# A change to a kernel

A Trainium2 kernel in raw Bass. Each change is traced through the code before it is run; then its result is given, and at the end why.

## The inputs

From the reference program:

~~~python
kernel_name = 'mk_lm_tower_d1_tok_ids2048_r4_351864'
~~~

The reference program's inputs, by name, type and shape:

~~~text
x: int32 [1, 2048]
L0_tok_emb_table: float32 [128, 512]
L0_tok_norm_weight: float32 [512]
L0_tok_proj_weight: float32 [512, 512]
L0_attn_Wq: float32 [16, 512, 32]
L0_attn_bq: float32 [16, 32]
L0_attn_Wk: float32 [16, 512, 32]
L0_attn_bk: float32 [16, 32]
L0_attn_Wv: float32 [16, 512, 32]
L0_attn_bv: float32 [16, 32]
L0_attn_Wo: float32 [512, 512]
L0_attn_bo: float32 [512]
L0_ffn_gate_w: float32 [512, 8]
L0_ffn_up_w: float32 [512, 2048]
L0_ffn_down_w: float32 [2048, 512]
L0_ffn_expert_weight: float32 [512, 512]
L0_ffn_ln_gamma: float32 [512]
L0_ffn_ln_beta: float32 [512]
~~~

## The kernel

This version passes the check below. Parts that the changes do not touch are left out, as marked.

~~~python
import concourse.bass as bass
from concourse import mybir
from contextlib import ExitStack
F32 = mybir.dt.float32
F16 = mybir.dt.float16
I32 = mybir.dt.int32
ALU = mybir.AluOpType
ACT = mybir.ActivationFunctionType
AX = mybir.AxisListType
ABSMAX = bass.bass_isa.ReduceOp.absmax
P = 128
SEQ = 2048
DM = 512
KC = DM // P
HEADS = 16
HD = DM // HEADS
INTER = 2048
IC = INTER // P
NEXP = 8
GT = 512
GROUPS = SEQ // GT
TILES = GT // P
HQ = HEADS // 4
UNITS = HQ * TILES
UBUF = 4
RING = 3
EXPERT_BANK = (0, 1, 0, 0)
# ... lines 28 to 34 stand in the diff
EPS_LN = 1e-5
def tower(nc, ids_col, emb, norm_w, proj_t, wq, wk, wv, bq, bk, bv, wo, bo, up, down, expert, gate, gamma, beta, out):
    ctx = ExitStack()
    with ctx:
        def sb(name, shape, dt):
# ... lines 40 to 42 left out
        wo_hl = sb("wo_hl", [P, 2, KC, DM], F16)
        up_hl = sb("up_hl", [P, 2, KC, INTER], F16)
        ex_hl = sb("ex_hl", [P, 2, KC, DM], F16)
        dn_hl = sb("dn_hl", [P, 2, IC, DM], F16)
        gt_hl = sb("gt_hl", [P, 2, KC, NEXP], F16)
        sc_hl = sb("sc_hl", [P, 2, HEADS, P], F16)
        tk_hl = sb("tk_hl", [P, 2, DM], F16)
        oht = sb("oht", [P, SEQ], F16)
        lnc = sb("lnc", [P, SEQ // P, P], F32)
        val = sb("val", [P, DM], F32)
        prob = sb("prob", [P, UBUF, 4, P], F32)
        probT = sb("probT", [P, 2, 4, GT], F32)
        yt_hl = sb("yt_hl", [P, 2, HQ, GT], F16)
# ... lines 56 to 69 left out
        raww = yt_hl[:, :, :, :].rearrange("p a k n -> p (a k n)").bitcast(F32).rearrange("p (k n) -> p k n", k=KC)
        rawe = probT[:, 1]
        probT0 = probT[:, 0].rearrange("p h t -> p (h t)").rearrange("p (b h t) -> p b h t", b=UBUF, h=4)
        wflat = dn_hl[:, :, :, :].rearrange("p a k n -> p (a k n)").bitcast(F32).rearrange("p (w k n) -> p w k n", w=4, k=KC)
        pj_sb, wq_sb, wk_sb, wv_sb = (wflat[:, i] for i in range(4))
# ... lines 75 to 77 left out
        bv_sb = exf[:, 3072:4096].bitcast(F32)
# ... lines 79 to 82 left out
        colT = pflat[:, 2 * DM:3 * DM].rearrange("p (k v) -> p k v", k=KC)
        kT = pflat[:, 3 * DM:4 * DM].rearrange("p (k v) -> p k v", k=KC)
        tok = sb("tok", [P, DM], F32)
        sflat = sc_hl[:, :, :, :].rearrange("p a h v -> p (a h v)").bitcast(F32)
        bo_sb = sflat[:, 0:DM]
# ... lines 88 to 99 left out
        rawg = sb("rawg", [P, KC, NEXP], F32)
# ... lines 101 to 103 left out
        mx = sb("mx", [P, 8], F32)
        am = sb("am", [P, 8], F32)
        p2 = sb("p2", [P, 8], F32)
        inv = sb("inv", [P, 8], F32)
        scl = sb("scl", [P, 8], F32)
# ... lines 109 to 118 left out
        rsum = sb("rsum", [P, UBUF, 4], F32)
        rinv = sb("rinv", [P, UBUF, 4], F32)
# ... lines 121 to 127 left out
        rsy = sb("rsy", [P, TILES], F32)
        top8 = sb("top8", [P, TILES, 8], F32)
        rout = sb("rout", [P, TILES], F32)
        nbias = sb("nbias", [P, TILES], F32)
        SC, TK, VL, WO, EX, GA, UP, DN = range(8)
# ... lines 133 to 138 stand in the diff
        s_ohr, s_cnt, s_lnraw, s_unseen, s_lnc = (sem(n) for n in ("s_ohr", "s_cnt", "s_lnraw", "s_unseen", "s_lnc"))
        s_var0, s_rs0, s_row, s_rowT, s_colT, s_proj, s_psb = (sem(n) for n in (
            "s_var0", "s_rs0", "s_row", "s_rowT", "s_colT", "s_proj", "s_psb"))
        s_qkv, s_qk, s_tab, s_ohT, s_oht = sem("s_qkv"), sem("s_qk"), sem("s_tab"), sem("s_ohT"), sem("s_oht")
        s_tsum, s_upsc, s_dnsc, s_vsum, s_ssq, s_ams, s_ssw, s_amw = (sem(n) for n in ("s_tsum", "s_upsc", "s_dnsc", "s_vsum", "s_ssq", "s_ams", "s_ssw", "s_amw"))
        s_mx, s_am, s_scl = sem("s_mx"), sem("s_am"), sem("s_scl")
        s_hi, s_lo, s_val = sem("s_hi"), sem("s_lo"), sem("s_val")
        s_whi, s_wlo, s_uphi, s_uplo, s_dnhi, s_dnlo = (sem(n) for n in (
            "s_whi", "s_wlo", "s_uphi", "s_uplo", "s_dnhi", "s_dnlo"))
        s_scored, s_added, s_max, s_exp, s_rec, s_norm, s_trn, s_pt = (sem(n) for n in (
            "s_scored", "s_added", "s_max", "s_exp", "s_rec", "s_norm", "s_trn", "s_pt"))
        s_pv, s_yh, s_yl = sem("s_pv"), sem("s_yh"), sem("s_yl")
        s_tg, s_wo, s_tokr, s_h1, s_bn, s_agg, s_ve, s_rs, s_x, s_xt, s_xh, s_xl, s_h1b = (sem(n) for n in (
            "s_tg", "s_wo", "s_tokr", "s_h1", "s_bn", "s_agg", "s_ve", "s_rs", "s_x", "s_xt", "s_xh", "s_xl", "s_h1b"))
# ... lines 153 to 157 left out
        def need(eng, s, value):
            if isinstance(value, int) and value <= 0:
                return
            eng.wait_ge(s, value)
# ... lines 162 to 165 left out
        def _(sp):
            for b in range(2):
                sp.sem_inc(s_out[b], 16)
            def load(dst, src, name):
                sp.dma_start(dst, src).then_inc(ld[name], 16)
            load(row, emb, "emb")
            load(idc[:, :].bitcast(I32), ids_col, "idc")
            load(nrm, norm_w.partition_broadcast(P), "nw")
            load(pj_sb, proj_t.rearrange("(k p) n -> p k n", p=P), "proj")
# ... lines 175 to 186 stand in the diff
            load(rawe, expert.rearrange("(k p) n -> p k n", p=P), "ex")
            load(rawg[:, :, :], gate.rearrange("(k p) n -> p k n", p=P), "gate")
            load(rawd[:, :].rearrange("p (k n) -> p k n", k=IC), down.rearrange("(k p) n -> p k n", p=P), "dn")
            sp.wait_ge(s_dnlo, 4)
            load(gam, gamma.partition_broadcast(P), "gam")
            load(bet, beta.partition_broadcast(P), "gam")
# ... lines 193 to 196 left out
            with sp.Fori(0, GROUPS) as g:
                store(g)
            for b in range(2):
                sp.wait_ge(s_out[b], 16 * (GROUPS * TILES // 2 + 1))
        @block.gpsimd
        def _(pool):
# ... lines 203 to 218 left out
            def all_largest(dst, src, n):
                pool.wait_ge(s_mx, n)
                nc.gpsimd.partition_all_reduce(dst, src, P, ABSMAX).then_inc(s_am, 1)
# ... lines 222 to 225 left out
            pool.wait_ge(s_ohr, 1)
            tiles = [ohr[:, 4 * b:4 * b + 4, :].rearrange("p j v -> p (j v)") for b in range(3)]
            nc.gpsimd.tensor_tensor(ohr_sum[:, 0], tiles[0], tiles[1], ALU.add).then_inc(s_tsum, 1)
            pool.wait_ge(s_tsum, 1)
            nc.gpsimd.tensor_tensor(ohr_sum[:, 1], ohr_sum[:, 0], tiles[2], ALU.add).then_inc(s_tsum, 1)
# ... lines 231 to 237 stand in the diff
                if k >= UP_SCALED:
                    nc.gpsimd.tensor_tensor(raw, raw, scl[:, UP:UP + 1].broadcast_to([P, INTER]), ALU.mult).then_inc(s_upsc, 1)
# ... lines 240 to 252 stand in the diff
                rsqrt(rsx[:, j:j + 1], vex[:, j:j + 1], 1).then_inc(s_rs, 1)
            row_norm(0, 0)
            pool.wait_ge(s_ssq, 4)
            nc.gpsimd.partition_all_reduce(ams[:, :], ssq[:, :], P, ABSMAX).then_inc(s_ams, 1)
            pool.wait_ge(s_ams, 1)
            nc.gpsimd.tensor_tensor(ams[:, 0:2], ams[:, 0:2], ams[:, 2:4], ALU.add).then_inc(s_ams, 1)
            pool.wait_ge(s_ams, 2)
            nc.gpsimd.tensor_tensor(ams[:, 0:1], ams[:, 0:1], ams[:, 1:2], ALU.add).then_inc(s_ams, 1)
            pool.wait_ge(s_ams, 3)
            nc.gpsimd.tensor_tensor(am[:, DN:DN + 1], ams[:, 0:1], root[:, 0:1], ALU.pow).then_inc(s_am, 1)
            def down_low(k):
                raw = rawd[:, k * 2048:(k + 1) * 2048]
                pool.wait_ge(s_dnhi, k + 1)
                if k >= DN_SCALED:
                    nc.gpsimd.tensor_tensor(raw, raw, scl[:, DN:DN + 1].broadcast_to([P, INTER]), ALU.mult).then_inc(s_dnsc, 1)
                    pool.wait_ge(s_dnsc, k - DN_SCALED + 1)
# ... lines 269 to 280 left out
            def row_plus_beta(j, g):
                nc.gpsimd.tensor_tensor(h1b[:, j], h1[:, j], bet, ALU.add).then_inc(s_h1b, 1)
            def finish(j, g):
                pool.wait_ge(s_zn, g * TILES + j + 1)
                nc.gpsimd.tensor_tensor(y[:, j], y[:, j], gam, ALU.mult).then_inc(s_zg, 1)
                pool.wait_ge(s_zg, g * TILES + j + 1)
                pool.wait_ge(s_out[j % 2], g * (8 * TILES) + (j // 2 + 1) * 16)
                nc.gpsimd.tensor_tensor(fin[:, j % 2], y[:, j], h1b[:, j], ALU.add).then_inc(s_fin, 1)
            pool.wait_ge(ld["gam"], 32)
            pool.wait_ge(s_h1, TILES)
            for j in range(TILES):
                row_plus_beta(j, 0)
            with pool.Fori(0, GROUPS - 1) as g:
# ... lines 294 to 297 left out
                nc.gpsimd.tensor_tensor(nbias[:, :], nmean[:, :], rsy[:, :], ALU.mult).then_inc(s_nb, 1)
# ... lines 299 to 302 left out
            for j in range(TILES):
                pool.wait_ge(s_vey, GROUPS + j)
                rsqrt(rsy[:, j:j + 1], vey[:, j:j + 1], 1).then_inc(s_rsy, 1)
        @block.scalar
        def _(act):
            def copy(dst, src, scale=None):
                if scale is None:
                    return nc.scalar.copy(dst, src)
                return nc.scalar.activation(dst, src, ACT.Copy, scale=scale)
            act.wait_ge(s_rowT, 1)
            copy(colT, psS[:, :]).then_inc(s_colT, 1)
            act.wait_ge(s_proj, 1)
# ... lines 315 to 321 stand in the diff
                nc.scalar.activation(unseen[:, b], lnc[:, 4 * b:4 * b + 4, :].rearrange("p j v -> p (j v)"), ACT.Relu,
                                     bias=lnb[:, 1:2], scale=-UNSEEN).then_inc(s_unseen, 1)
            ln_counts(0)
            ln_counts(1)
            for b in range(2):
                act.wait_ge(s_ohT, b + 1)
                copy(oht[:, b * 1024:(b + 1) * 1024], psU[b][:, :].bitcast(F16)).then_inc(s_oht, 1)
# ... lines 329 to 338 stand in the diff
                                     accum_out=ssw[:, n:n + 1]).then_inc(s_ssw, 1)
            def up_high(k):
                act.wait_ge(s_scl, 1)
                last = copy(up_hl[:, 0, k], rawu[:, k * INTER:(k + 1) * INTER], scl[:, UP:UP + 1])
                if k >= UP_SCALED:
                    last.then_inc(s_uphi, 1)
# ... lines 345 to 359 stand in the diff
            def expert_high():
                act.wait_ge(s_vsum, 1)
                copy(ex_hl[:, 0], rawe, scl[:, EX:EX + 1]).then_inc(s_whi, 1)
                copy(gt_hl[:, 0], rawg[:, :, :], scl[:, GA:GA + 1]).then_inc(s_whi, 1)
            def down_squares(k):
                act.wait_ge(ld["dn"], 16)
                nc.scalar.activation(dn_hl[:, 1, 4 * k:4 * k + 4].rearrange("p k n -> p (k n)"),
                                     rawd[:, k * 2048:(k + 1) * 2048], ACT.Square,
                                     accum_out=ssq[:, k:k + 1]).then_inc(s_ssq, 1)
            def exps(u, g):
                act.wait_ge(s_max, g * UNITS + u + 1)
                for h in range(4):
                    last = nc.scalar.activation(prob[:, u % UBUF, h, :], prob[:, u % UBUF, h, :], ACT.Exp,
                                                bias=nmax[:, u % UBUF, h:h + 1], accum_out=rsum[:, u % UBUF, h:h + 1])
# ... lines 374 to 380 stand in the diff
                copy(yt_hl[:, 0, :, j * P:(j + 1) * P], (psT, psY[3])[j % 2][:, :].rearrange("p (q t) -> p q t", q=HQ)).then_inc(s_yh, 1)
            def evac_probs(u, g):
                q, j = u // TILES, u % TILES
                ps = psT
                act.wait_ge(s_trn, g * UNITS + u + 1)
                if q >= 2 and j == 0:
                    act.wait_ge(s_pv, g * HQ + q - 1)
                copy(probT[:, q % 2, :, j * P:(j + 1) * P],
                     ps[:, :].rearrange("p (h t) -> p h t", h=4)).then_inc(s_pt, 1)
            def evac_y(q, g):
                act.wait_ge(s_pv, g * HQ + q + 1)
                copy(yt_hl[:, 0, q], psT[:, :]).then_inc(s_yh, 1)
            def token_rows(j, g, ps=psS):
                act.wait_ge(s_tg, g * TILES + j + 1)
                if j >= 2:
                    act.wait_ge(s_h1, g * TILES + j - 1)
                copy(tokr[:, j % 2], ps[:, :], inv[:, TK:TK + 1]).then_inc(s_tokr, 1)
            def split_x(j, g, ps):
                act.wait_ge(s_xt, g * TILES + j + 1)
                copy(xt_hl[:, 0, :, j * P:(j + 1) * P],
                     ps[:, :].rearrange("p (k t) -> p k t", k=KC)).then_inc(s_xh, 1)
            def square(i, g):
# ... lines 403 to 408 left out
                nc.scalar.activation(sqr[:, i % 2], relu[:, i % 2], ACT.Square).then_inc(s_sq, 1)
# ... lines 410 to 412 left out
                copy(sq_hl[:, i % RING, 0], sqr[:, i % 2]).then_inc(s_sh, 1)
# ... lines 414 to 416 left out
                                     bias=nbias[:, j:j + 1]).then_inc(s_zn, 1)
            exps(0, 0)
            exps(1, 0)
            for u in range(UNITS):
                if u < UNITS - 2:
# ... lines 422 to 450 stand in the diff
                for i in range(IC):
                    square(i, g)
                    if i > TILES and i % TILES == 1:
                        evac_y(i // TILES - 1, g + 1)
# ... lines 455 to 457 left out
                evac_probs(UNITS - 1, g + 1)
                evac_y(HQ - 1, g + 1)
                for j in range(3):
                    token_rows(j, g + 1)
                split_x(0, g + 1, psU[1])
                token_rows(3, g + 1)
                split_x(1, g + 1, psU[1])
# ... lines 465 to 471 left out
        def _(dve):
            chain = [0]
            def link(ins):
                chain[0] += 1
                ins.then_inc(s_dve, 1)
                dve.wait_ge(s_dve, chain[0])
            def largest(col, src, ax):
                return nc.vector.tensor_reduce(mx[:, col:col + 1], src, ax, ALU.max, apply_absolute_value=True)
# ... lines 480 to 483 left out
            def scales(a, b, n):
                dve.wait_ge(s_am, n)
                link(nc.vector.tensor_scalar(p2[:, a:b], am[:, a:b], 2.0 ** -100, 2.0 ** 100, ALU.max, ALU.min))
                link(nc.vector.tensor_scalar(p2[:, a:b].bitcast(I32), p2[:, a:b].bitcast(I32), 0x7F800000, None,
                                             ALU.bitwise_and))
                link(nc.vector.tensor_scalar(inv[:, a:b], p2[:, a:b], 2.0 ** -TOP, None, ALU.mult))
                link(nc.vector.tensor_scalar(scl[:, a:b].bitcast(I32), p2[:, a:b].bitcast(I32), 0x7F800000, None,
                                             ALU.bitwise_xor))
                link(nc.vector.tensor_scalar(scl[:, a:b], scl[:, a:b], 2.0 ** (TOP - 1), None, ALU.mult))
                nc.vector.tensor_scalar(p2[:, a:b], scl[:, a:b], 1.0, None, ALU.mult).then_inc(s_scl, 1)
            def low(dst, src, high, col, s_high, s_low, n):
                dve.wait_ge(s_high, n)
                nc.vector.scalar_tensor_tensor(dst, src, scl[:, col:col + 1], high, ALU.mult,
                                               ALU.subtract).then_inc(s_low, 1)
            dve.wait_ge(s_iota, 1)
            link(nc.vector.tensor_copy(iota_v, iota_vi))
            dve.wait_ge(ld["idc"], 16)
            wrap(idc[:, :].bitcast(I32), tmpc2[:, :], tmpc[:, :])
            dve.wait_ge(ld["emb"], 16)
            link(nc.vector.tensor_tensor_reduce(out=tok[:, :], in0=row, in1=row, scale=1.0, scalar=0.0, op0=ALU.mult,
                                                op1=ALU.add, accum_out=stat[:, 0, 3:4]))
            nc.vector.tensor_scalar(stat[:, 0, 0:1], stat[:, 0, 3:4], 1.0 / DM, EPS_RMS, ALU.mult,
                                    ALU.add).then_inc(s_var0, 1)
            dve.wait_ge(ld["nw"], 16)
            dve.wait_ge(s_rs0, 1)
            nc.vector.scalar_tensor_tensor(row, row, stat[:, 1, 0:1], nrm, ALU.mult, ALU.mult).then_inc(s_row, 1)
            nc.vector.tensor_tensor(ohr, iota_v.unsqueeze(1).broadcast_to([P, SEQ // P, P]),
                                    tmpc2[:, :].unsqueeze(2).broadcast_to([P, SEQ // P, P]), ALU.is_equal).then_inc(s_ohr, 1)
            def up_largest(k):
                dve.wait_ge(ld[f"up{k}"], 16)
# ... lines 514 to 520 left out
            nc.vector.tensor_scalar(stat[:, 0, 1:2], stat[:, 0, 3:4], 1.0 / DM, EPS_RMS, ALU.mult,
                                    ALU.add).then_inc(s_var0, 1)
# ... lines 523 to 526 left out
            nc.vector.tensor_scalar(stat[:, 0, 2:3], stat[:, 0, 5:6], EPS_LN, None, ALU.add).then_inc(s_var0, 1)
            dve.wait_ge(s_rs0, 3)
            nc.vector.tensor_scalar(row, tok[:, :], stat[:, 0, 4:5], stat[:, 1, 2:3], ALU.subtract,
                                    ALU.mult).then_inc(s_row, 1)
            dve.wait_ge(ld["bo"], 16)
# ... lines 532 to 534 left out
            def counts_done(b):
                lb = lnc[:, 4 * b:4 * b + 4, :].rearrange("p j v -> p (j v)")
                dve.wait_ge(s_unseen, b + 1)
                nc.vector.tensor_tensor(lb, lb, unseen[:, b], ALU.subtract).then_inc(s_lnc, 1)
            counts_done(0)
            dve.wait_ge(ld["bqk"], 32)
            dve.wait_ge(s_qkv, 1)
            for m in range(KC):
                last = nc.vector.tensor_scalar(qT[:, m], psU[0][:, m * P:(m + 1) * P], bqk[:, 0, m:m + 1], float(HD) ** -0.5,
                                               ALU.add, ALU.mult)
            last.then_inc(s_qk, 1)
            up_largest(2)
            dve.wait_ge(s_qkv, 2)
            for m in range(KC):
                last = nc.vector.tensor_scalar(kT[:, m], psU[1][:, m * P:(m + 1) * P], bqk[:, 1, m:m + 1], None, ALU.add)
            last.then_inc(s_qk, 1)
# ... lines 551 to 577 stand in the diff
                low(ex_hl[:, 1], rawe, ex_hl[:, 0], EX, s_whi, s_wlo, 2)
                low(gt_hl[:, 1], rawg[:, :, :], gt_hl[:, 0], GA, s_whi, s_wlo, 3)
            def undo_factors(which):
                if which == KO:
                    link(nc.vector.tensor_scalar(kap[:, KO:KO + 1], inv[:, VL:VL + 1], inv[:, WO:WO + 1], None, ALU.mult))
                    return
                link(nc.vector.tensor_scalar(kap[:, KE:KE + 1], inv[:, GA:GA + 1], inv[:, EX:EX + 1],
                                             2.0 ** (-2 * XSHIFT), ALU.mult, ALU.mult))
                link(nc.vector.tensor_scalar(kap[:, KY:KY + 1], inv[:, UP:UP + 1], 2.0 ** RSHIFT, None, ALU.mult))
                link(nc.vector.tensor_scalar(kap[:, KY:KY + 1], kap[:, KY:KY + 1], kap[:, KY:KY + 1], inv[:, DN:DN + 1],
                                             ALU.mult, ALU.mult))
            def down_high(k):
                raw = rawd[:, k * 2048:(k + 1) * 2048].rearrange("p (k n) -> p k n", k=4)
                last = nc.vector.tensor_scalar(dn_hl[:, 0, 4 * k:4 * k + 4], raw, scl[:, DN:DN + 1], None, ALU.mult)
                if k < DN_SCALED:
                    last = nc.vector.tensor_scalar(raw, raw, scl[:, DN:DN + 1], None, ALU.mult)
                last.then_inc(s_dnhi, 1)
            def carry_wait():
                nc.vector.tensor_copy(carrier[:, :], half[:, 0:1])
            def bias_and_max(u, g, ps=psS, tile=None):
                if tile is None:
                    tile = g * TILES + u % TILES
                dve.wait_ge(s_scored, g * UNITS + u + 1)
                need(dve, s_trn, g * UNITS + u + 1 - UBUF)
                nc.vector.scalar_tensor_tensor(
                    prob[:, u % UBUF], ps[:, :].rearrange("p (h v) -> p h v", h=4), inv[:, SC:SC + 1],
                    lnc[:, bass.ds(tile, 1), :].broadcast_to([P, 4, P]), ALU.mult, ALU.add).then_inc(s_added, 1)
                dve.wait_ge(s_added, g * UNITS + u + 1)
                nc.vector.tensor_reduce(nmax[:, u % UBUF], prob[:, u % UBUF], AX.X, ALU.max, negate=True).then_inc(s_max, 1)
            def normalise(u, g):
                dve.wait_ge(s_exp, g * UNITS + u + 1)
                nc.vector.reciprocal(rinv[:, u % UBUF], rsum[:, u % UBUF]).then_inc(s_rec, 1)
                dve.wait_ge(s_rec, g * UNITS + u + 1)
                nc.vector.tensor_tensor(prob[:, u % UBUF], prob[:, u % UBUF],
                                        rinv[:, u % UBUF].unsqueeze(2).broadcast_to([P, 4, P]), ALU.mult).then_inc(s_norm, 1)
            def low_y(q, g):
                dve.wait_ge(s_yh, g * HQ + q + 1)
                nc.vector.tensor_tensor(yt_hl[:, 1, q], psT[:, :], yt_hl[:, 0, q], ALU.subtract).then_inc(s_yl, 1)
            def low_y_alone(j):
                dve.wait_ge(s_yh, j + 1)
                t = slice(j * P, (j + 1) * P)
                nc.vector.tensor_tensor(yt_hl[:, 1, :, t], (psT, psY[3])[j % 2][:, :].rearrange("p (q t) -> p q t", q=HQ),
                                        yt_hl[:, 0, :, t], ALU.subtract).then_inc(s_yl, 1)
            def residual(j, g, ps=psT):
                dve.wait_ge(s_wo, g * TILES + j + 1)
                dve.wait_ge(s_tokr, g * TILES + j + 1)
                need(dve, s_h1b, g * TILES)
                nc.vector.scalar_tensor_tensor(h1[:, j], ps[:, :], kap[:, KO:KO + 1], tokr[:, j % 2], ALU.mult,
                                               ALU.add).then_inc(s_h1, 1)
                dve.wait_ge(s_h1, g * TILES + j + 1)
# ... lines 628 to 632 left out
                nc.vector.tensor_scalar(vex[:, j:j + 1], mvx[:, j, 1:2], EPS_LN, 2.0 ** (-2 * XSHIFT), ALU.add,
                                        ALU.mult).then_inc(s_ve, 1)
            def layer_norm(j, g):
                dve.wait_ge(s_rs, g * TILES + j + 1)
                if j >= 2:
                    dve.wait_ge(s_xt, g * TILES + j - 1)
                nc.vector.tensor_scalar(xrow[:, j % 2], h1[:, j], mvx[:, j, 0:1], rsx[:, j:j + 1], ALU.subtract,
                                        ALU.mult).then_inc(s_x, 1)
            def low_x(j, g, ps):
                dve.wait_ge(s_xh, g * TILES + j + 1)
                c = slice(j * P, (j + 1) * P)
                nc.vector.tensor_tensor(xt_hl[:, 1, :, c], ps[:, :].rearrange("p (k t) -> p k t", k=KC),
                                        xt_hl[:, 0, :, c], ALU.subtract).then_inc(s_xl, 1)
# ... lines 646 to 660 left out
            def expert_rows(j, g, ps=None):
# ... lines 662 to 665 left out
                nc.vector.tensor_scalar(y[:, j], (ps or psU[EXPERT_BANK[j]])[:, :], rout[:, j:j + 1], None, ALU.mult).then_inc(s_moe, 1)
            def shared_rows(j, g):
                dve.wait_ge(s_dt, g * TILES + j + 1)
                dve.wait_ge(s_moe, g * TILES + j + 1)
                nc.vector.scalar_tensor_tensor(y[:, j], psY[j][:, :], kap[:, KY:KY + 1], y[:, j], ALU.mult,
                                               ALU.add).then_inc(s_yev, 1)
                dve.wait_ge(s_yev, g * TILES + j + 1)
                nc.vector.bn_stats(bny[:, j], y[:, j]).then_inc(s_bny, 1)
            def shared_norm(g):
# ... lines 675 to 681 left out
                nc.vector.tensor_scalar(vey[:, :], mvy[:, :, 1], EPS_LN, None, ALU.add).then_inc(s_vey, 1)
            def last_rows(j, g):
                shared_rows(j, g)
                dve.wait_ge(s_bny, g * TILES + j + 1)
                link(nc.vector.bn_aggr(mvy[:, j], bny[:, j]))
                nc.vector.tensor_scalar(vey[:, j:j + 1], mvy[:, j, 1:2], EPS_LN, None, ALU.add).then_inc(s_vey, 1)
                link(nc.vector.scalar_tensor_tensor(y[:, j], y[:, j], mvy[:, j, 0:1], gam, ALU.subtract, ALU.mult))
# ... lines 689 to 691 left out
                nc.vector.scalar_tensor_tensor(fin[:, j % 2], y[:, j], rsy[:, j:j + 1], h1b[:, j], ALU.mult,
                                               ALU.add).then_inc(s_fin, 1)
            for u in range(3):
                bias_and_max(u, 0, psY[u % 2], u // HQ)
            for u in range(UNITS):
                normalise(u, 0)
                if u < UNITS - 3:
# ... lines 699 to 726 stand in the diff
            low_x(TILES - 1, 0, psU[0])
            with dve.Fori(0, GROUPS - 1) as g:
                routing(g)
                for i in range(IC):
                    if i > 0:
# ... lines 732 to 736 left out
                normalise(UNITS - 1, g + 1)
# ... lines 738 to 767 left out
        def _(pe):
            mm = nc.tensor.matmul
            def split_product(dst, stat_hl, mov_hl, n, steps, start=True, stop=True):
                for k in range(steps):
                    for a, b in ((0, 0), (0, 1), (1, 0)):
                        last = mm(dst, stat_hl(a, k), mov_hl(b, k), start=start and k == 0 and a == b,
                                  stop=stop and k == steps - 1 and a == 1)
                return last
            def counts(b, dst):
                before = [ohr[:, i, :] for i in range(4)] if b == 1 else [] if b == 0 else [
                    ohr_sum[:, b - 2, i * P:(i + 1) * P] for i in range(4)]
                for j in range(4):
                    c = slice(j * P, (j + 1) * P)
                    earlier = before + [ohr[:, 4 * b + i, :] for i in range(j)]
                    for n, rows in enumerate(earlier):
                        mm(dst[:, c], ones[:, :], rows, start=n == 0, stop=False)
                    last = mm(dst[:, c], tri[:, :], ohr[:, 4 * b + j, :], start=not earlier, stop=True)
                last.then_inc(s_cnt, 1)
            def token_columns(n):
                pe.wait_ge(s_row, n + 1)
                for k in range(KC):
                    last = nc.tensor.transpose(psS[:, k * P:(k + 1) * P], row[:, k * P:(k + 1) * P], ident[:, :])
# ... lines 790 to 792 left out
            pe.wait_ge(ld["proj"], 16)
            pe.wait_ge(s_colT, 1)
            for k in range(KC):
                last = mm(psT[:, :], colT[:, k], pj_sb[:, k], start=k == 0, stop=k == KC - 1)
            last.then_inc(s_proj, 1)
            pe.wait_ge(s_ohr, 1)
            counts(0, bank[0])
            counts(1, bank[1])
            for j in range(SEQ // P):
                c = slice((j % 8) * P, (j % 8 + 1) * P)
# ... lines 803 to 811 stand in the diff
            for i, w in enumerate((wq_sb, wk_sb)):
                pe.wait_ge(ld["wq" if i == 0 else "wk"], 16)
                for m in range(KC):
                    for k in range(KC):
# ... lines 816 to 832 stand in the diff
                              start=a == 0, stop=a == 1)
                last.then_inc(s_scored, 1)
            def score(u, g):
                q, j = u // TILES, u % TILES
                need(pe, s_added, g * UNITS + u)
                if u == 0:
                    need(pe, s_tokr, g * TILES)
                table_rows(psS, bass.ds(g * GT + j * P, P), q)
            def score_alone(u):
                j, q = u // HQ, u % HQ
                need(pe, s_added, u - 1)
                table_rows(psY[u % 2], slice(j * P, (j + 1) * P), q)
            def probs_transposed(ps, u):
                for h in range(4):
                    last = nc.tensor.transpose(ps[:, h * P:(h + 1) * P], prob[:, u % UBUF, h, :], ident[:, :])
                last.then_inc(s_trn, 1)
            def transpose_probs(u, g):
                pe.wait_ge(s_norm, g * UNITS + u + 1)
                need(pe, s_pt, g * UNITS + u)
                if u % TILES == 0 and u > 0:
                    pe.wait_ge(s_yl, g * HQ + u // TILES)
                if u == 0:
                    need(pe, s_h1, g * TILES)
# ... lines 856 to 863 stand in the diff
                    c = (4 * q + h) * HD
                    last = mm(psT[HD * h:HD * (h + 1), :], val[:, c:c + HD], probT[:, q % 2, h, :],
                              start=True, stop=True)
                last.then_inc(s_pv, 1)
            def attend_alone(u):
                j, q = u // HQ, u % HQ
                pe.wait_ge(s_pt, u + 1)
                if q == 0:
                    need(pe, s_yl, j - 1)
                for h in range(4):
                    c = (4 * q + h) * HD
                    last = mm((psT, psY[3])[j % 2][HD * h:HD * (h + 1), q * P:(q + 1) * P], val[:, c:c + HD],
# ... lines 876 to 889 stand in the diff
                    pe.wait_ge(s_added, (g + 1) * UNITS)
# ... lines 891 to 905 stand in the diff
                last.then_inc(s_xt, 1)
            def gate_logits(g):
                pe.wait_ge(s_tokr, (g + 1) * TILES)
                for j in range(TILES):
                    pe.wait_ge(s_xl, g * TILES + j + 1)
                    c = slice(j * P, (j + 1) * P)
                    last = split_product(psS[:, j * NEXP:(j + 1) * NEXP], lambda a, k: xt_hl[:, a, k, c],
                                         lambda b, k: gt_hl[:, b, k, :], NEXP, KC)
                last.then_inc(s_gate, 1)
            def up_chunk(i, g):
# ... lines 916 to 918 left out
                split_product(psU[i % 2][:, :], lambda a, k: up_hl[:, a, k, c], lambda b, k: xt_hl[:, b, k, :], GT,
                              KC).then_inc(s_up, 1)
            def down_tile(j, i, g):
                c = slice(j * P, (j + 1) * P)
                return split_product(psY[j][:, :], lambda a, k: sq_hl[:, i % RING, a, c],
                                     lambda b, k: dn_hl[:, b, i], DM, 1, start=i == 0, stop=i == IC - 1)
# ... lines 925 to 929 left out
            def expert_product(j, g, ps=None):
                if ps is not None:
                    pe.wait_ge(s_moe, g * TILES + j)
                elif j < 2:
                    pe.wait_ge(s_relu, g * IC + IC - 1 + j)
                else:
                    pe.wait_ge(s_moe, g * TILES + 2 * j - 3)
# ... lines 937 to 962 stand in the diff
            with pe.Fori(0, GROUPS - 1) as g:
                gate_logits(g)
                for i in range(IC):
                    up_chunk(i, g)
# ... lines 967 to 994 left out
            for i in range(IC):
                up_chunk(i, GROUPS - 1)
                if i == 0:
                    pe.wait_ge(s_rout, GROUPS)
# ... lines 999 to 1002 left out
            pe.wait_ge(s_sl, GROUPS * IC)
            for j in range(TILES):
                down_tile(j, IC - 1, GROUPS - 1).then_inc(s_dt, 1)
# ... lines 1006 to 1033 left out
~~~

## The check

Each version is built for the chip and then run in the instruction-level simulator with its race detector on. The run must end, and the outputs must be finite and agree with the reference within bounds. A version can fail by a data race, a semaphore race, a deadlock, NaN or inf, wrong values, a read of memory that it has not written, or a refusal by the build. The simulator fills memory that was never written with NaN and refuses most reads of bytes that still belong to an earlier tile.

## Change 1, to the kernel above

~~~diff
--- before.py
+++ after.py
@@ -28,7 +28,10 @@
 TOP = 14
 XSHIFT = 11
 RSHIFT = 17
-UP_SCALED, DN_SCALED = 2, 2
+UP_SCALED, DN_SCALED = 1, 3
+VAL_UNIT = 4
+DN_HIGH = (9, 10, 12, 13)
+DN_SQUARES = (5, 6, 8, 9)
 TINY = 1e-18
 UNSEEN = 1e28
 EPS_RMS = 1e-6
@@ -133,6 +136,7 @@
         KO, KE, KY = range(3)
         bank = [ctx.enter_context(nc.psum_tensor(f"bank{i}", [P, 512], F32)) for i in range(8)]
         psY, psU, psS, psT = bank[0:4], bank[4:6], bank[6], bank[7]
+        count_bank = bank[0:3] + [psS]
         ld = {n: sem("ld_" + n) for n in ("idc", "emb", "nw", "proj", "wq", "wk", "wv", "bqk", "bv", "bo",
                                           "wo", "up0", "up1", "up2", "up3", "gate", "ex", "dn", "gam")}
         s_iota, s_pool0, s_dve, s_act = sem("s_iota"), sem("s_pool0"), sem("s_dve"), sem("s_act")
@@ -175,12 +179,12 @@
             for k in range(2):
                 load(rawu[:, k * INTER:(k + 1) * INTER], up[k * P:(k + 1) * P, :], f"up{k}")
             load(wq_sb, wq.rearrange("(k p) n -> p k n", p=P), "wq")
+            load(bo_sb, bo.partition_broadcast(P), "bo")
             load(bqk[:, 0], bq, "bqk")
             load(bqk[:, 1], bk, "bqk")
             load(wk_sb, wk.rearrange("(k p) n -> p k n", p=P), "wk")
             load(wv_sb, wv.rearrange("(k p) n -> p k n", p=P), "wv")
             load(bv_sb, bv.partition_broadcast(P), "bv")
-            load(bo_sb, bo.partition_broadcast(P), "bo")
             for k in range(2, KC):
                 load(rawu[:, k * INTER:(k + 1) * INTER], up[k * P:(k + 1) * P, :], f"up{k}")
             load(raww, wo.rearrange("(k p) n -> p k n", p=P), "wo")
@@ -231,7 +235,7 @@
             token_norm(1)
             token_norm(2)
             all_largest(am[:, UP:UP + 1], mx[:, UP:UP + 1], 1)
-            all_largest(am[:, SC:VL + 1], mx[:, SC:VL + 1], 2)
+            all_largest(am[:, SC:TK + 1], mx[:, SC:TK + 1], 2)
             def up_low(k):
                 raw = rawu[:, k * INTER:(k + 1) * INTER]
                 pool.wait_ge(s_uphi, k + 1)
@@ -240,13 +244,15 @@
                     pool.wait_ge(s_upsc, k - UP_SCALED + 1)
                 nc.gpsimd.tensor_tensor(up_hl[:, 1, k], raw, up_hl[:, 0, k], ALU.subtract).then_inc(s_uplo, 1)
             up_low(0)
+            up_low(1)
             pool.wait_ge(s_mx, 3)
+            nc.gpsimd.partition_all_reduce(am[:, VL:VL + 1], mx[:, VL:VL + 1], P, ABSMAX).then_inc(s_amw, 1)
             nc.gpsimd.partition_all_reduce(am[:, GA:GA + 1], mx[:, GA:GA + 1], P, ABSMAX).then_inc(s_amw, 1)
             pool.wait_ge(s_ssw, 2)
             nc.gpsimd.partition_all_reduce(amw[:, :], ssw[:, :], P, ABSMAX).then_inc(s_amw, 1)
-            pool.wait_ge(s_amw, 2)
+            pool.wait_ge(s_amw, 3)
             nc.gpsimd.tensor_tensor(am[:, WO:EX + 1], amw[:, :], root[:, 0:2], ALU.pow).then_inc(s_am, 1)
-            for k in range(1, KC):
+            for k in range(2, KC):
                 up_low(k)
             def row_norm(j, g):
                 pool.wait_ge(s_ve, g * TILES + j + 1)
@@ -315,7 +321,7 @@
             copy(tok[:, :], psT[:, :]).then_inc(s_psb, 1)
             def ln_counts(b):
                 act.wait_ge(s_cnt, b + 1)
-                nc.scalar.activation(lnc[:, 4 * b:4 * b + 4, :].rearrange("p j v -> p (j v)"), bank[b][:, :], ACT.Ln,
+                nc.scalar.activation(lnc[:, 4 * b:4 * b + 4, :].rearrange("p j v -> p (j v)"), count_bank[b][:, :], ACT.Ln,
                                      bias=lnb[:, 0:1]).then_inc(s_lnraw, 1)
             def push_down(b):
                 act.wait_ge(s_lnraw, b + 1)
@@ -329,10 +335,11 @@
             push_down(0)
             act.wait_ge(s_rowT, 2)
             copy(colT, psS[:, :]).then_inc(s_colT, 1)
-            for b in range(2, GROUPS):
-                ln_counts(b)
-            for b in range(1, GROUPS):
-                push_down(b)
+            ln_counts(2)
+            push_down(1)
+            push_down(2)
+            ln_counts(3)
+            push_down(3)
             def row_squares(n, w, l):
                 act.wait_ge(ld[l], 16)
                 nc.scalar.activation(up_hl[:, 1, n], w.rearrange("p k n -> p (k n)"), ACT.Square,
@@ -345,15 +352,13 @@
             def up_scaled(k):
                 raw = rawu[:, k * INTER:(k + 1) * INTER]
                 copy(raw, raw, scl[:, UP:UP + 1]).then_inc(s_uphi, 1)
-            row_squares(0, raww, "wo")
             up_high(0)
             up_scaled(0)
             act.wait_ge(s_scl, 2)
             for j in range(4):
                 copy(sc_hl[:, 0].rearrange("p (c j) v -> p c j v", j=4)[:, :, j, :],
                      bank[j][:, :].rearrange("p (c v) -> p c v", v=P), scl[:, SC:SC + 1]).then_inc(s_hi, 1)
-            copy(tk_hl[:, 0], tok[:, :], scl[:, TK:TK + 1]).then_inc(s_hi, 1)
-            row_squares(1, rawe, "ex")
+            up_high(1)
             def output_high():
                 act.wait_ge(s_scl, 3)
                 copy(wo_hl[:, 0], raww, scl[:, WO:WO + 1]).then_inc(s_whi, 1)
@@ -374,7 +379,7 @@
                 last.then_inc(s_exp, 1)
             def evac_probs_alone(u):
                 act.wait_ge(s_trn, u + 1)
-                copy(probT0[:, u % UBUF], psU[u % 2][:, :].rearrange("p (h t) -> p h t", h=4)).then_inc(s_pt, 1)
+                copy(probT0[:, u % UBUF], psU[1][:, :].rearrange("p (h t) -> p h t", h=4)).then_inc(s_pt, 1)
             def evac_y_alone(j):
                 act.wait_ge(s_pv, j + 1)
                 act.wait_ge(s_wlo, 1)
@@ -422,29 +427,32 @@
                     exps(u + 2, 0)
                 evac_probs_alone(u)
                 j, step = u // HQ - 1, u % HQ
-                if step == 0 and j >= 1:
-                    act.wait_ge(s_uplo, KC)
-                    split_x(j - 1, 0, psS)
                 if step == 0 and j >= 0:
                     evac_y_alone(j)
+                if step == 1 and j >= 1:
+                    act.wait_ge(s_uplo, KC)
+                    split_x(j - 1, 0, psU[0])
                 if step == 2 and j >= 0:
                     act.wait_ge(s_uplo, 1)
                     token_rows(j, 0)
                 if u == 0:
-                    up_high(1)
+                    row_squares(0, raww, "wo")
                 if u == 1:
+                    row_squares(1, rawe, "ex")
+                    copy(tk_hl[:, 0], tok[:, :], scl[:, TK:TK + 1]).then_inc(s_hi, 1)
+                if u == 2:
+                    up_high(2)
+                if u == 3:
                     output_high()
-                if u == 2:
-                    up_scaled(1)
-                if u in (3, 4):
-                    up_high(u - 1)
-                if u == 5:
+                if u == 4:
+                    up_high(3)
+                if u == 7:
                     expert_high()
-                if u in (6, 7, 8, 9):
-                    down_squares(u - 6)
+                if u in DN_SQUARES:
+                    down_squares(DN_SQUARES.index(u))
             evac_y_alone(TILES - 1)
-            split_x(TILES - 2, 0, psS)
             token_rows(TILES - 1, 0)
+            split_x(TILES - 2, 0, psU[0])
             split_x(TILES - 1, 0, psU[0])
             act.wait_ge(s_dnlo, 4)
             with act.Fori(0, GROUPS - 1) as g:
@@ -551,27 +559,23 @@
             up_largest(3)
             largest(UP, mxs[:, :], AX.X).then_inc(s_mx, 1)
             dve.wait_ge(s_mx, 1)
-            for b in range(1, GROUPS):
-                counts_done(b)
             scales(UP, UP + 1, 1)
-            dve.wait_ge(s_qkv, 3)
-            dve.wait_ge(ld["bv"], 16)
-            nc.vector.tensor_tensor(val[:, :], psT[:, :], bv_sb, ALU.add).then_inc(s_vsum, 1)
-            dve.wait_ge(s_vsum, 1)
-            link(largest(VL, val[:, :], AX.X))
             dve.wait_ge(s_tab, 1)
             for j in range(4):
                 link(nc.vector.tensor_reduce(mxs[:, j:j + 1], bank[j][:, :], AX.X, ALU.max, apply_absolute_value=True))
             largest(SC, mxs[:, :], AX.X).then_inc(s_mx, 1)
-            scales(SC, VL + 1, 2)
+            dve.wait_ge(s_qkv, 3)
+            dve.wait_ge(ld["bv"], 16)
+            nc.vector.tensor_tensor(val[:, :], psT[:, :], bv_sb, ALU.add).then_inc(s_vsum, 1)
+            scales(SC, TK + 1, 2)
             dve.wait_ge(ld["gate"], 16)
-            largest(GA, rawg[:, :, :], AX.XY).then_inc(s_mx, 1)
-            nc.vector.tensor_scalar(val[:, :], val[:, :], scl[:, VL:VL + 1], None, ALU.mult).then_inc(s_val, 1)
+            link(largest(GA, rawg[:, :, :], AX.XY))
             for j in range(4):
                 low(sc_hl[:, 1].rearrange("p (c j) v -> p c j v", j=4)[:, :, j, :],
                     bank[j][:, :].rearrange("p (c v) -> p c v", v=P),
                     sc_hl[:, 0].rearrange("p (c j) v -> p c j v", j=4)[:, :, j, :], SC, s_hi, s_lo, j + 1)
-            low(tk_hl[:, 1], tok[:, :], tk_hl[:, 0], TK, s_hi, s_lo, 5)
+            dve.wait_ge(s_vsum, 1)
+            largest(VL, val[:, :], AX.X).then_inc(s_mx, 1)
             def output_low():
                 low(wo_hl[:, 1], raww, wo_hl[:, 0], WO, s_whi, s_wlo, 1)
             def expert_low():
@@ -699,28 +703,32 @@
                     bias_and_max(u + 3, 0, psY[(u + 3) % 2], (u + 3) // HQ)
                 j, step = u // HQ - 1, u % HQ
                 if step == 0 and j >= 1:
-                    low_x(j - 1, 0, psS)
+                    layer_norm(j - 1, 0)
                 if step == 1 and j >= 0:
                     low_y_alone(j)
-                if u == 0:
-                    scales(WO, GA + 1, 3)
-                if u == 1:
+                if step == 1 and j >= 1:
+                    low_x(j - 1, 0, psU[0])
+                if u in (0, 1, 2):
+                    counts_done(u + 1)
+                if u == 3:
+                    scales(VL, GA + 1, 3)
+                    nc.vector.tensor_scalar(val[:, :], val[:, :], scl[:, VL:VL + 1], None, ALU.mult).then_inc(s_val, 1)
                     undo_factors(KO)
-                if u == 2:
+                if u == 4:
+                    low(tk_hl[:, 1], tok[:, :], tk_hl[:, 0], TK, s_hi, s_lo, 5)
                     output_low()
-                if u == 6:
+                if u == 8:
                     expert_low()
-                if step == 2 and j >= 0:
+                if step == 3 and j >= 0:
                     dve.wait_ge(s_uplo, 2)
                     residual(j, 0, psY[2])
-                if step == 3 and j >= 0:
-                    layer_norm(j, 0)
-                if u == 10:
-                    scales(DN, DN + 1, 4)
-                if u in (10, 11, 12, 13):
-                    down_high(u - 10)
+                if u in DN_HIGH:
+                    if u == DN_HIGH[0]:
+                        scales(DN, DN + 1, 4)
+                    down_high(DN_HIGH.index(u))
+            layer_norm(TILES - 2, 0)
             low_y_alone(TILES - 1)
-            low_x(TILES - 2, 0, psS)
+            low_x(TILES - 2, 0, psU[0])
             residual(TILES - 1, 0, psY[2])
             undo_factors(KE)
             layer_norm(TILES - 1, 0)
@@ -803,9 +811,8 @@
                 last = nc.tensor.transpose(psU[j // 8][:, :].bitcast(F16)[:, c], ohr[:, j, :], identh)
                 if j % 8 == 7:
                     last.then_inc(s_ohT, 1)
-            for b in range(2, GROUPS):
-                pe.wait_ge(s_tsum, b - 1)
-                counts(b, bank[b])
+            pe.wait_ge(s_tsum, 1)
+            counts(2, count_bank[2])
             token_columns(1)
             pe.wait_ge(s_colT, 2)
             pe.wait_ge(s_oht, 2)
@@ -816,17 +823,19 @@
                         last = mm(psU[i][:, m * P:(m + 1) * P], w[:, k, m * P:(m + 1) * P], colT[:, k],
                                   start=k == 0, stop=k == KC - 1)
                 last.then_inc(s_qkv, 1)
-            pe.wait_ge(ld["wv"], 16)
-            for k in range(KC):
-                last = mm(psT[:, :], colT[:, k], wv_sb[:, k], start=k == 0, stop=k == KC - 1)
-            last.then_inc(s_qkv, 1)
+            pe.wait_ge(s_tsum, 2)
+            counts(3, count_bank[3])
             pe.wait_ge(s_qk, 2)
-            pe.wait_ge(s_lnraw, GROUPS)
+            pe.wait_ge(s_lnraw, 3)
             for c in range(KC):
                 for j in range(4):
                     r = slice(HD * j, HD * (j + 1))
                     last = mm(bank[j][:, c * P:(c + 1) * P], qT[r, c, :], kT[r, c, :], start=True, stop=True)
             last.then_inc(s_tab, 1)
+            pe.wait_ge(ld["wv"], 16)
+            for k in range(KC):
+                last = mm(psT[:, :], colT[:, k], wv_sb[:, k], start=k == 0, stop=k == KC - 1)
+            last.then_inc(s_qkv, 1)
             def table_rows(ps, t, q):
                 for a in range(2):
                     last = mm(ps[:, :], oht[:, t], sc_hl[:, a, 4 * q:4 * q + 4, :].rearrange("p h v -> p (h v)"),
@@ -856,8 +865,8 @@
                 probs_transposed(psT, u)
             def transpose_probs_alone(u):
                 pe.wait_ge(s_norm, u + 1)
-                need(pe, s_pt, u - 1)
-                probs_transposed(psU[u % 2], u)
+                need(pe, s_pt, u)
+                probs_transposed(psU[1], u)
             def attend(q, g):
                 pe.wait_ge(s_pt, g * UNITS + (q + 1) * TILES)
                 for h in range(4):
@@ -876,14 +885,17 @@
                               probT0[:, u % UBUF, h, :], start=True, stop=True)
                 if q == HQ - 1:
                     last.then_inc(s_pv, 1)
-            def output_rows(j, g, psK, psO):
+            def token_rows(j, g):
                 t = bass.ds(g * GT + j * P, P)
                 for a in range(2):
-                    last = mm(psK[:, :], oht[:, t], tk_hl[:, a], start=a == 0, stop=a == 1)
+                    last = mm(psS[:, :], oht[:, t], tk_hl[:, a], start=a == 0, stop=a == 1)
                 last.then_inc(s_tg, 1)
+            def output_rows(j, ps, chunks):
                 c = slice(j * P, (j + 1) * P)
-                split_product(psO[:, :], lambda a, k: yt_hl[:, a, k, c], lambda b, k: wo_hl[:, b, k], DM,
-                              KC).then_inc(s_wo, 1)
+                last = split_product(ps[:, :], lambda a, k: yt_hl[:, a, chunks[k], c], lambda b, k: wo_hl[:, b, chunks[k]],
+                                     DM, len(chunks), start=chunks[0] == 0, stop=chunks[-1] == KC - 1)
+                if chunks[-1] == KC - 1:
+                    last.then_inc(s_wo, 1)
             def attention_out(j, g):
                 if j == 0:
                     pe.wait_ge(s_yl, (g + 1) * HQ)
@@ -891,15 +903,17 @@
                 else:
                     pe.wait_ge(s_tokr, g * TILES + j)
                     pe.wait_ge(s_h1, g * TILES + j)
-                output_rows(j, g, psS, psT)
+                token_rows(j, g)
+                output_rows(j, psT, (0, 1, 2, 3))
             def attention_out_alone(j):
+                need(pe, s_tokr, j)
+                token_rows(j, 0)
+                need(pe, s_h1, j)
                 pe.wait_ge(s_yl, j + 1)
-                need(pe, s_xl, j)
-                need(pe, s_h1, j)
-                output_rows(j, 0, psS, psY[2])
+                output_rows(j, psY[2], (0, 1))
             def transpose_rows(j, g, ps, bank_free):
                 pe.wait_ge(s_x, g * TILES + j + 1)
-                pe.wait_ge(*bank_free)
+                need(pe, *bank_free)
                 for k in range(KC):
                     last = nc.tensor.transpose(ps[:, k * P:(k + 1) * P], xrow[:, j % 2, k * P:(k + 1) * P],
                                                ident[:, :])
@@ -937,26 +951,34 @@
                 c = slice(j * P, (j + 1) * P)
                 split_product((ps or psU[EXPERT_BANK[j]])[:, :], lambda a, k: xt_hl[:, a, k, c], lambda b, k: ex_hl[:, b, k], DM,
                               KC).then_inc(s_ex, 1)
-            pe.wait_ge(s_lo, 5)
-            pe.wait_ge(s_val, 1)
+            pe.wait_ge(s_lo, 4)
             for u in range(3):
                 score_alone(u)
             for u in range(UNITS):
                 if u < UNITS - 3:
                     score_alone(u + 3)
                 transpose_probs_alone(u)
-                if u > 0:
+                if u == VAL_UNIT:
+                    pe.wait_ge(s_val, 1)
+                    for v in range(u):
+                        attend_alone(v)
+                elif u > VAL_UNIT:
                     attend_alone(u - 1)
                 j, step = u // HQ - 1, u % HQ
+                if step == 0 and j >= 1:
+                    transpose_rows(j - 1, 0, psU[0], (s_xl, j - 1))
                 if step == 1 and j >= 0:
                     if j == 0:
                         pe.wait_ge(s_wlo, 1)
+                        pe.wait_ge(s_lo, 5)
                     attention_out_alone(j)
-                if step == 3 and j >= 0:
-                    transpose_rows(j, 0, psS, (s_tokr, j + 1))
+                if step == 2 and j >= 0:
+                    output_rows(j, psY[2], (2, 3))
+            transpose_rows(TILES - 2, 0, psU[0], (s_xl, TILES - 2))
             attend_alone(UNITS - 1)
             attention_out_alone(TILES - 1)
-            transpose_rows(TILES - 1, 0, psU[0], (s_pt, UNITS))
+            output_rows(TILES - 1, psY[2], (2, 3))
+            transpose_rows(TILES - 1, 0, psU[0], (s_xl, TILES - 1))
             pe.wait_ge(s_wlo, 3)
             pe.wait_ge(s_uplo, KC)
             pe.wait_ge(s_dnlo, 4)
~~~

### Trace

1. Hunks in order.
   - Constants: `UP_SCALED` becomes 1 and `DN_SCALED` 3; `VAL_UNIT`, `DN_HIGH` and `DN_SQUARES` are new.
   - `count_bank = bank[0:3] + [psS]`: count 3 moves to bank 6.
   - SP: the `bo` load moves earlier.
   - Pool: the second reduce covers SC:TK; `up_low(1)` moves before the `s_mx` 3 wait; the VL reduce goes on `s_amw`, whose wait becomes 3.
   - ACT: the `ln_counts`/`push_down` order changes; `row_squares` (writes `up_hl[:, 1, n]`) moves to u=0 and 1; the `tk_hl` copy moves to u=1; probabilities are read from `psU[1]` only; `split_x` uses `psU[0]`.
   - DVE: the VL maximum, `counts_done`, `scales(VL, GA+1, 3)` and the scaling of `val` are moved.
   - PE: the v projection follows the table; `attend_alone(0..2)` is deferred to u=4; token rows are split from output rows; row transposes use `psU[0]`.

2. Counts on `s_mx`, `s_am` and `s_scl`. UP gives `s_mx` 1, SC gives 2, and VL gives 3; GA is now linked before VL, so both columns exist at 3. Pool's VL and GA reduces and the `amw` reduce make `s_amw` 3, matching `pool.wait_ge(s_amw, 3)`; the `pow` then makes `s_am` 3. `scales(VL, GA + 1, 3)` covers VL, WO, EX and GA. The counts agree.

3. Can the waits up to u=4 form a cycle? Pool needs `s_uphi` 2, which `up_high(1)` gives on ACT before the exps (1 >= `UP_SCALED`). It needs `s_ssw` 2 from ACT u=0 and u=1, which depend on `s_trn` 1 and 2. Those need `s_norm` 1 and 2 from DVE u=0 and u=1, and `s_lo` 4, which depends on `s_scl` 2 and `s_am` 2. DVE waits for `s_am` 3 only at u=3, after `normalise(3)` and `bias_and_max(6)`. PE waits for `s_val` at u=4 after `transpose_probs_alone(4)`, and DVE gives it at u=3. No cycle shows among the printed lines.

4. Bank 6 for count 3. `pe.wait_ge(s_colT, 2)` precedes `counts(3, count_bank[3])`, so the transposed row has left psS. The next PE write of psS is `token_rows(0, 0)` at u=5, after `pe.wait_ge(s_lo, 5)`. DVE makes that fifth increment at u=4, after `counts_done(3)` at u=2, which waits for `s_unseen` 4; that follows ACT's wait on `s_lnraw` 4. The read of bank 6 is therefore closed.

5. `row_squares`. The line is `nc.scalar.activation(up_hl[:, 1, n], w.rearrange("p k n -> p (k n)"), ACT.Square,`. Its full output is scratch: 4*512 = 2048 fp16 elements, exactly `up_hl[:, 1, n]`; only `ssw` is wanted. The other writer is Pool: `nc.gpsimd.tensor_tensor(up_hl[:, 1, k], raw, up_hl[:, 0, k], ALU.subtract).then_inc(s_uplo, 1)`.
   - Before the change, `row_squares(0, raww, "wo")` ran ahead of `up_scaled(0)`, whose `s_uphi` 1 releases `up_low(0)`. `row_squares(1, ...)` likewise preceded `up_high(1)`, and Pool waited for `s_ssw` 2 before `up_low(1)`. The scratch was dead before the real data came.
   - After the change, `up_scaled(0)` and `up_high(1)` are issued first, making `s_uphi` 1 and 2. Pool may run `up_low(0)` and `up_low(1)` at once, while ACT writes the squares to the same bytes at u=0 and u=1.

6. Does something order ACT's square at u=0 against `up_low(0)`? ACT's waits on the way are `s_max` 1 to 3, `s_trn` 1 and `ld["wo"]`. `s_trn` 1 comes from PE after `s_norm` 1 and `s_lo` 4; DVE's part depends on `s_am` 2, which Pool gives before `up_low(0)`, not after. The first printed ACT wait on `s_uplo` is `act.wait_ge(s_uplo, 1)` at step 2 with j=0, which is u=6. In the other direction, `up_low(0)` waits only for `s_uphi` 1, issued before the square. As the Trainium skill's architecture page says, engines have their own streams and synchronize only through semaphores. Two writers of `up_hl[:, 1, 0]` are unordered; chunk 1 has the same gap at u=1, since Pool's `s_ssw` wait now stands after `up_low(1)`. If the squares land last, wo squares stay as the low half of up chunk 0, so the values would be wrong too.

7. `attend_alone` deferred. `probT0` has `UBUF` = 4 slots. At u=4 PE does `transpose_probs_alone(4)`, making `s_trn` 5, then `pe.wait_ge(s_val, 1)`, then `attend_alone(0)`, which reads `probT0[:, 0]`. ACT's `evac_probs_alone(4)` waits only for `act.wait_ge(s_trn, u + 1)`, which is 5, and writes `probT0[:, 4 % 4]`, slot 0. Might ACT wait for the attend by another route? Its `exps(6, 0)` needs `s_max` 7 from DVE u=3, and `output_high` at u=3 needs `s_scl` 3; neither comes from an attend, as `s_pv` is raised only at q=3. So write and read of slot 0 are unordered, a second race.
   - The old order at u=4 had attends 0 to 2 issued before transpose 4, and slot 0's read preceded the transpose that released its refill.

8. Remaining places. `psU[1]` is a single buffer now, and `need(pe, s_pt, u)` guards it before each transpose. `psU[0]` is guarded by `(s_xl, j - 1)`, which `need` skips at zero for the first; its earlier use is released by `pe.wait_ge(s_qk, 2)`. `psY[2]` is protected by `need(pe, s_h1, j)`, with its first use after `s_lo` 4, which follows the `low` read of bank 2. The down chunks: `down_high` scales `raw` for k < 3 and Pool scales k=3, consistent with `k - DN_SCALED + 1`.

9. Weighing. Steps 2 to 4 give no earlier failure. The squares race of steps 5 and 6 is met first, at u=0, and holds on every schedule because no semaphore path joins the two writes; the slot 0 race at u=4 follows. The race detector should report unordered accesses to SBUF before wrong values could be compared, so a data race is forecast.

Verdict before the run: it fails with a data race (chance of passing: 3 in 100).

### Result

The version failed with a data race.

~~~text
RaceCondition: Single-core race (core 0)
WRITE(up_hl) without proper synchronization with prior op WRITE(up_hl) which is Pool instruction #26, but this WRITE is only synchronized with Pool instructions through #24.
Prior Instruction I-160 :  PL TensorTensor wait:S[s_uphi]>=1 out=[dt.float16@up_hl_set+8192:[[16384, 128], [1, 2048]]] in=[dt.float32@rawu_set:[[8192, 128], [1, 2048]], dt.float16@up_hl_set:[[16384, 128], [1, 2048]]] op=AluOpType.subtract  update:S[s_uplo]++1
Current Instruction I-351 : ACT Activation wait:S[ld_wo]>=16 out=[dt.float16@up_hl_set+8192:[[16384, 128], [1, 2048]], dt.float32@ssw_set:[[2, 128], [1, 1]]] in=[dt.float32@yt_hl_set:[[2048, 128], [1, 2048]], 0, 1, 0] func=ActivationFunctionType.Square  update:S[s_ssw]++1
~~~

## Trying a fix

Steps 5 and 6 found it: Pool #26, I-160, is `up_low(0)`; ACT I-351 is `row_squares(0, raww, "wo")`. The squares need free scratch: `dn_hl[:, 1]`'s `wk_sb` bytes are dead there. For step 7's slot 0, `VAL_UNIT` 3 puts `attend_alone(0)` before transpose 4.

~~~diff
--- before.py
+++ after.py
@@ -30,5 +30,5 @@
 RSHIFT = 17
 UP_SCALED, DN_SCALED = 1, 3
-VAL_UNIT = 4
+VAL_UNIT = 3
 DN_HIGH = (9, 10, 12, 13)
 DN_SQUARES = (5, 6, 8, 9)
@@ -343,5 +343,6 @@
             def row_squares(n, w, l):
                 act.wait_ge(ld[l], 16)
-                nc.scalar.activation(up_hl[:, 1, n], w.rearrange("p k n -> p (k n)"), ACT.Square,
+                nc.scalar.activation(dn_hl[:, 1, 4 * n:4 * n + 4].rearrange("p k n -> p (k n)"),
+                                     w.rearrange("p k n -> p (k n)"), ACT.Square,
                                      accum_out=ssw[:, n:n + 1]).then_inc(s_ssw, 1)
             def up_high(k):
~~~

ACT reaches the squares after `s_max`, which DVE raises after `s_qkv` 3, so PE has read `wk_sb`. `down_squares` reuses the bytes after `s_scl` 3, which depends on `s_ssw` 2. At u=3 DVE gives `s_val` without needing an attend, so the earlier wait closes no cycle; transpose 4 then follows the slot 0 read. The remaining risk is an alias in a left-out line or another reordering that the first message hid. Chance of passing: 77 in 100.

The patched version passed the check.

The run confirms that the two edits of the patch together pass the check; the patched version was not run on a chip. The patch cures the fault by giving the squares bytes that no longer hold live `wk_sb` data. `VAL_UNIT = 3` was not tested alone, so the race on `probT0` slot 0 rests on the code. It gives up one unit of the deferral of `attend_alone`. That no left-out line uses the new scratch bytes at that time cannot be read from the printed code; the passing run reported no conflict on them.

## Why change 1 failed

The rule, from the Trainium skill's architecture page, is that engines synchronize only through semaphores, and unsynced access to the same memory is a real hazard. Before the change, ACT's issue order put the first Square ahead of the `s_uphi` increment, and Pool's `s_ssw` wait protected the second. A chip would be exposed too: if the squares land last, they stand as low halves of `up`.

The trace in hindsight. The forecast was right, and steps 5 and 6 decided it. Step 6's list of ACT's waits leaves out `act.wait_ge(s_scl, 2)`, which stands between `up_scaled(0)` and the loop; it depends on `s_am` 2, which Pool gives before `up_low(0)`, so it orders nothing here. Step 7's second race, on `probT0` slot 0, was not reported by the failing run, but the code supports it. The patched version lacks it, since `VAL_UNIT = 3` issues attends 0 to 2 before transpose 4, whose `s_trn` 5 releases the refill. Step 3's view that the waits form no cycle is not tested by the failing run; the patched version's run ends with the wait on `s_val` one unit earlier, at u=3.

To carry over. When an instruction with a throwaway output is moved, or an instruction that uses the same bytes is moved past its wait, find who else reads or writes those scratch bytes and check that a semaphore still orders the two.
